# A change to a kernel

A Trainium2 kernel in raw Bass. Each change is traced through the code before it is run; then its result is given, and at the end why.

## The inputs

From the reference program:

~~~python
kernel_name = 'mk_decoder_postln_d2_seqx_r8_3d9e60'
~~~

The reference program's inputs, by name, type and shape:

~~~text
x: float32 [4, 256, 256]
ctx_2048: float32 [4, 256, 256]
L0_attn_Wq: float32 [256, 2048]
L0_attn_Wk: float32 [256, 2048]
L0_attn_Wv: float32 [256, 2048]
L0_attn_Wo: float32 [2048, 256]
L0_xattn_decay: float32 [1, 16, 1]
L0_ffn_norm_w: float32 [256]
L0_ffn_gate_w: float32 [32, 256]
L0_ffn_w13: float32 [32, 256, 256]
L0_ffn_w2: float32 [32, 128, 256]
L0_ffn_shared_gate_w: float32 [256, 128]
L0_ffn_shared_up_w: float32 [256, 128]
L0_ffn_shared_down_w: float32 [128, 256]
L1_attn_w_q: float32 [256, 2048]
L1_attn_w_kv: float32 [256, 1024]
L1_attn_w_dense: float32 [2048, 256]
L1_xattn_Wi: float32 [768, 16]
L1_xattn_bi: float32 [16]
L1_xattn_Wf: float32 [768, 16]
L1_xattn_bf: float32 [16]
L1_xattn_ln_scale: float32 [256]
L1_ffn_gate_weight: float32 [64, 256]
L1_ffn_inv_mapping: int32 [8, 8]
L1_ffn_mask_up_W: float32 [8, 256, 8]
L1_ffn_gate_W: float32 [8, 176, 256]
L1_ffn_gate_qa: float32 [8, 8, 8, 256]
L1_ffn_gate_qb: float32 [8, 8, 176, 8]
L1_ffn_gate_scale: float32 [8, 176]
L1_ffn_up_W: float32 [8, 176, 256]
L1_ffn_up_qa: float32 [8, 8, 8, 256]
L1_ffn_up_qb: float32 [8, 8, 176, 8]
L1_ffn_up_scale: float32 [8, 176]
L1_ffn_down_W: float32 [8, 256, 176]
L1_ffn_down_qa: float32 [8, 8, 8, 176]
L1_ffn_down_qb: float32 [8, 8, 256, 8]
L1_ffn_down_scale: float32 [8, 256]
L1_ffn_sh_gate_W: float32 [352, 256]
L1_ffn_sh_up_W: float32 [352, 256]
L1_ffn_sh_down_W: float32 [256, 352]
~~~

## The kernel

This version passes the check below. Parts that the changes do not touch are left out, as marked.

~~~python
from contextlib import ExitStack
import concourse.bass as bass
from concourse import mybir
import numpy as np
P = 128
B, S, D = 4, 256, 256
T = B * S
NT = T // P
DC = D // P
QT = S // P
HALF = T // 2
H, HD = 16, 128
CAUSAL = P + S
LN_EPS = 1e-5
# ... lines 15 to 22 left out
AX = mybir.AxisListType.X
# ... lines 24 to 33 left out
    def sb(self, name, shape, dt=F32):
        return self.stack.enter_context(self.nc.sbuf_tensor(name, shape, dt))
# ... lines 36 to 55 left out
class NormState:
    def __init__(self, m, k, tag, t=None, sq=None):
        self.t = t if t is not None else m.sb(f"{tag}_t", [P, NT, D])
        self.sq = sq if sq is not None else m.sb(f"{tag}_sq", [P, 2, D])
        self.sum = m.sb(f"{tag}_sum", [P, NT])
        self.nmean = m.sb(f"{tag}_nmean", [P, NT])
        self.ssq = m.sb(f"{tag}_ssq", [P, NT])
        self.var = m.sb(f"{tag}_var", [P, NT])
        self.rstd = m.sb(f"{tag}_rstd", [P, NT])
# ... lines 65 to 75 left out
    def squares(self, act, tile):
        act.wait_ge(self.centred, tile + 1)
        at_least(act, self.squared, tile - 1)
        act.activation(self.sq[:, tile % 2, :], self.t[:, tile, :], ACT.Square, bias=self.nmean[:, tile:tile + 1],
                       accum_out=self.ssq[:, tile:tile + 1]).then_inc(self.squared, 1)
    def power(self, pool, tile, eps=LN_EPS):
        pool.wait_ge(self.squared, tile + 1)
        pool.tensor_scalar(self.var[:, tile:tile + 1], self.ssq[:, tile:tile + 1], 1.0 / D, eps,
                           ALU.mult, ALU.add).then_inc(self.var_done, 1)
        pool.wait_ge(self.var_done, tile + 1)
        pool.tensor_tensor(self.rstd[:, tile:tile + 1], self.var[:, tile:tile + 1], self.k.minus_half[:, 0:1],
                           ALU.pow).then_inc(self.rstd_done, 1)
    def apply(self, dve, tile):
        dve.wait_ge(self.rstd_done, tile + 1)
        dve.tensor_scalar(self.k.x[:, tile, :], self.t[:, tile, :], self.nmean[:, tile:tile + 1],
                          self.rstd[:, tile:tile + 1], ALU.add, ALU.mult).then_inc(self.normed, 1)
class WideNormState(NormState):
# ... lines 93 to 127 left out
    def squares(self, act, tile):
        act.wait_ge(self.inverted, tile + 1)
        at_least(act, self.squared, tile - 1)
        act.activation(self.sq[:, tile % 2, :], self.t[:, tile, :], ACT.Square, scale=self.inv[:, tile:tile + 1],
                       accum_out=self.ssq[:, tile:tile + 1]).then_inc(self.squared, 1)
    def power(self, pool, tile):
        one = slice(tile, tile + 1)
        def chain(ins):
            self.steps += 1
            ins.then_inc(self.step, 1)
            pool.wait_ge(self.step, self.steps)
        pool.wait_ge(self.prepared, tile + 1)
        pool.wait_ge(self.squared, tile + 1)
        chain(pool.tensor_scalar(self.var[:, one], self.ssq[:, one], 1.0 / D, self.eps_part[:, one], ALU.mult, ALU.add))
        chain(pool.tensor_tensor(self.rstd[:, one], self.var[:, one], self.k.minus_half[:, 0:1], ALU.pow))
        chain(pool.tensor_scalar(self.ok[:, one], self.reach2[:, one], self.ssq[:, one], 1.0, ALU.mult, ALU.is_lt))
        chain(pool.tensor_tensor(self.factor[:, one], self.rstd[:, one], self.ok[:, one], ALU.mult))
        pool.tensor_tensor(self.scaled[:, one], self.factor[:, one], self.inv[:, one], ALU.mult
                           ).then_inc(self.rstd_done, 1)
# ... lines 147 to 150 left out
class Attend:
    PROBS = 4
    TURN, MIX, KEEP = 2, 3, 4
    def __init__(self, m, k, tag, spare):
# ... lines 155 to 157 left out
        self.nmax = m.sb(f"{tag}_nmax", [P, self.PROBS, QT])
        self.total = m.sb(f"{tag}_total", [P, self.PROBS, QT])
        self.rtotal = m.sb(f"{tag}_rtotal", [P, self.PROBS, QT])
# ... lines 161 to 231 left out
def layer0_attention(nc, k, I):
    with ExitStack() as stack:
# ... lines 234 to 268 left out
        with nc.Block() as block:
# ... lines 270 to 339 left out
            def _(dve):
                def rotate_in(h, c):
# ... lines 342 to 347 left out
                    dve.tensor_tensor(by_cos[:, r, :].rearrange("p (b s) -> p b s", b=2),
                                      proj_ps[:, c % 2, :].rearrange("p (b s) -> p b s", b=2),
                                      cos[:, None, :].to_broadcast([P, 2, S]), ALU.mult)
# ... lines 351 to 363 left out
                dve.tensor_tensor(k.cT[:, :, :], k.cT[:, :, :], k.cT[:, :, :], ALU.mult).then_inc(squared, 1)
                dve.wait_ge(squared, 1)
                for c in range(DC):
                    for b in range(B):
                        dve.tensor_tensor_scan(k.cT[:, c, b * S:(b + 1) * S], k.decay[:, c:c + 1].to_broadcast([P, S]),
                                               k.cT[:, c, b * S:(b + 1) * S], 0.0, ALU.mult, ALU.add)
# ... lines 370 to 382 left out
            def _(pool):
                def rotate(h, c, par):
# ... lines 385 to 389 left out
                    pool.tensor_tensor(by_sin[:, r2, :].rearrange("p (b s) -> p b s", b=2),
                                       swapped[:, r, :].rearrange("p (b s) -> p b s", b=2),
                                       sin[:, None, :].to_broadcast([P, 2, S]), ALU.mult).then_inc(sin_done, 1)
# ... lines 393 to 413 left out
            def _(act):
# ... lines 415 to 436 left out
                for i in range(ZERO_DMAS):
                    act.dma_start(k.slots[i * P * rows:(i + 1) * P * rows, :].rearrange("(p r) d -> p (r d)", p=P),
                                  k.zeros[:, None, :].to_broadcast([P, rows * D // k.zeros.shape[1], k.zeros.shape[1]])
# ... lines 440 to 464 left out
def layer0_tail(nc, k, I):
    PAIRS = NT // 2
    with ExitStack() as stack:
# ... lines 468 to 510 left out
        with nc.Block() as block:
            @block.tensor
            def _(pe):
                for t2 in range(PAIRS):
                    at_least(pe, r_kept, t2 - 1)
                    for i in range(2):
                        for c in range(DC):
                            last = pe.transpose(turn_ps[:, t2 % 2, i * D + c * P:i * D + (c + 1) * P],
                                                k.cT[:, c, (2 * t2 + i) * P:(2 * t2 + i + 1) * P], k.ident[:, :])
# ... lines 520 to 531 left out
                def logits(g):
                    pe.wait_ge(k.hT_ready, 2 * g + 2)
                    at_least(pe, centred, g)
                    for t in (2 * g, 2 * g + 1):
                        for c in range(DC):
                            last = pe.matmul(logit_ps[:, t * E0:(t + 1) * E0], k.hT[:, c, t * P:(t + 1) * P],
                                             k.gate_w[:, c, :], start=c == 0, stop=c == DC - 1)
                    last.then_inc(logits_done, 1)
# ... lines 540 to 547 left out
                def shared_up(half):
                    pe.wait_ge(k.hT_ready, 4 * half + 4)
                    at_least(pe, act_done, half)
                    for j in range(2):
                        for c in range(DC):
                            last = pe.matmul(up_ps[:, j, :], k.sh_up[:, c, j * I0:(j + 1) * I0],
                                             k.hT[:, c, half * HALF:(half + 1) * HALF], start=c == 0, stop=c == DC - 1)
                    last.then_inc(up_done, 1)
                for t in range(NT):
                    at_least(pe, ln_a.summed, t - 1)
                    for h in range(H):
                        if h == 4 and t >= 4 and t % 2 == 0:
                            logits((t - 4) // 2)
# ... lines 561 to 567 left out
                shared_up(0)
                logits(2)
# ... lines 570 to 572 left out
                logits(3)
                count(3)
                shared_up(1)
# ... lines 576 to 585 left out
            def _(dve):
# ... lines 587 to 607 left out
                def centre(g):
# ... lines 609 to 612 left out
                    dve.tensor_tensor(logit[:, ts, :], these, nmax[:, ts, None].to_broadcast([P, 2, E0]), ALU.add
                                      ).then_inc(centred, 1)
                def choose(g):
                    ts = slice(2 * g, 2 * g + 2)
                    dve.wait_ge(scored, g + 1)
                    for t in (2 * g, 2 * g + 1):
                        last = dve.max(top[:, t, :], score[:, t, :])
                    chain(last)
                    for t in (2 * g, 2 * g + 1):
                        last = dve.max_index(top_at[:, t, :], top[:, t, :], score[:, t, :])
                    chain(last)
                    chain(dve.tensor_copy(expert[:, ts, :], top_at[:, ts, 0:TOP0]))
                    chain(dve.tensor_tensor(chosen[:, ts, :, :],
                                            k.iota_e[:, None, None, :].to_broadcast([P, 2, TOP0, E0]),
                                            expert[:, ts, :, None].to_broadcast([P, 2, TOP0, E0]), ALU.is_equal))
                    with nc.allow_low_precision("0 and 1"):
                        dve.tensor_reduce(mask[:, ts, :], chosen[:, ts, :, :].rearrange("p t k e -> p t e k"), AX,
                                          ALU.add).then_inc(masked, 1)
                    dve.tensor_scalar(base[:, ts, :], expert[:, ts, :], float(CAP), None, ALU.mult)
                    chain(dve.tensor_reduce(total[:, ts], top[:, ts, 0:TOP0], AX, ALU.add))
                    chain(dve.reciprocal(rtotal[:, ts], total[:, ts]))
                    dve.tensor_tensor(k.weight[:, ts, :], top[:, ts, 0:TOP0],
                                      rtotal[:, ts, None].to_broadcast([P, 2, TOP0]), ALU.mult)
# ... lines 636 to 651 left out
                for t in range(NT + 1):
# ... lines 653 to 662 left out
                    if t >= 3 and t % 2:
                        centre((t - 3) // 2)
                        choose((t - 3) // 2)
                centre(3)
                choose(3)
# ... lines 668 to 715 left out
            def _(pool):
# ... lines 717 to 722 left out
                for t in range(NT + 1):
                    if t < NT:
                        ln_a.power(pool, t)
                    if t >= 5:
                        scatter(t - 5, (2, 3))
                    if t >= 1:
# ... lines 729 to 733 left out
                        pool.tensor_tensor(rrstd[:, u:u + 1], rvar[:, u:u + 1], k.minus_half[:, 0:1], ALU.pow
# ... lines 735 to 739 left out
                    if t < NT:
                        ln_b.power(pool, t)
# ... lines 742 to 957 left out
def layer1_loads(sp, k, I):
    sp.dma_start(k.wo1[:, :, :], I["L1_attn_w_dense"].rearrange("(h p) d -> p h d", p=P)).then_inc(k.wo1_in, 16)
    for c in range(DC):
        sp.dma_start(k.cT[:, c, :], I["ctxT"][c * P:(c + 1) * P, :]).then_inc(k.ctx1_in, 16)
    for dst, name in k.loads1:
        sp.dma_start(dst, I[name]).then_inc(k.ctx1_in, 16)
def layer1_attention(nc, k, I):
    UNITS = B * H
    STEPS = 2 * H
    with ExitStack() as stack:
# ... lines 968 to 999 left out
        with nc.Block() as block:
# ... lines 1001 to 1017 left out
            def _(pool):
# ... lines 1019 to 1029 left out
                ln.power(pool, 0)
                gather(2)
                ln.power(pool, 1)
                gather(3)
                ln.power(pool, 2)
                cut_low(0)
                cut_low(1)
                ln.power(pool, 3)
# ... lines 1038 to 1041 left out
                ln.power(pool, 4)
# ... lines 1043 to 1046 left out
                ln.power(pool, 5)
                cut_low(6)
                cut_low(7)
                ln.power(pool, 6)
                cut_low(8)
                cut_low(9)
                ln.power(pool, 7)
# ... lines 1054 to 1156 left out
            def _(act):
                def keep(kind, which):
# ... lines 1159 to 1161 left out
                    if kind == "x":
# ... lines 1163 to 1165 left out
                        done = act.activation(x_p.h[:, :, cells], both, ACT.Copy)
                    elif kind == "v":
                        done = act.activation(v[:, which, :], from_, ACT.Copy)
                    elif kind == "k":
                        half, g = divmod(which, GROUPS)
                        done = act.activation(kT[:, g, half * HALF:(half + 1) * HALF], from_, ACT.Copy)
                    else:
                        done = act.activation(q[:, which % 2, :], from_, ACT.Copy, scale=HD ** -0.5)
                    done.then_inc(job_kept, 1)
# ... lines 1175 to 1202 left out
def layer1_project(nc, k, I):
    with ExitStack() as stack:
# ... lines 1205 to 1211 left out
        with nc.Block() as block:
# ... lines 1213 to 1220 left out
            def high(act):
# ... lines 1222 to 1224 left out
                for c in range(DC):
                    act.activation(k.c_p.h[:, c, :], k.cT[:, c, :], ACT.Copy).then_inc(c_high, 1)
            @block.vector
            def _(dve):
                for c in range(DC):
                    dve.wait_ge(c_high, c + 1)
                    dve.tensor_tensor(k.c_p.l[:, c, :], k.cT[:, c, :], k.c_p.h[:, c, :], ALU.subtract
# ... lines 1232 to 1242 left out
            def _(pool):
                for t in range(NT):
                    ln.power(pool, t)
            norm_tail(block, k, ln, turn_ps, turned, project, act_first=high)
LH, LW = 16, 16
STACKS = LH // 2
# ... lines 1249 to 1252 left out
GROUPS_B = LH // GROUP
NQ = QT * LH
# ... lines 1255 to 1257 left out
def layer1_gates(nc, k, I):
    with ExitStack() as stack:
# ... lines 1260 to 1286 left out
        with nc.Block() as block:
            @block.tensor
            def _(pe):
                pe.wait_ge(k.ctx1_in, k.ctx1_loads)
                pe.wait_ge(k.xT_ready, k.xT_count)
                for ps, w in ((f_ps, k.w_f), (i_ps, k.w_i)):
                    for b in range(B):
                        for c in range(GATE_K):
                            moving = k.xT if c < DC else k.cT
# ... lines 1296 to 1311 left out
                for n, (rows, done) in enumerate(((g, g_done), (least, least_done))):
                    pe.wait_ge(done, 1)
                    for s in range(QT):
# ... lines 1315 to 1318 left out
            def _(act):
# ... lines 1320 to 1327 left out
                act.activation(e[:, :], mag[:, :], ACT.Exp, scale=-1.0).then_inc(e_done, 1)
# ... lines 1329 to 1337 left out
            def _(dve):
# ... lines 1339 to 1349 left out
                chain(dve.tensor_tensor_scan(F[:, :], k.ones[:, 0:1].to_broadcast([P, S]), logf[:, :], 0.0, ALU.mult,
# ... lines 1351 to 1355 left out
                chain(dve.tensor_tensor_scan(M[:, :], k.ones[:, 0:1].to_broadcast([P, S]), g[:, :], -1e38, ALU.mult,
# ... lines 1357 to 1379 left out
            def _(sp):
                sp.wait_ge(nM_done, 1)
                sp.wait_ge(v_zero, 1)
                for b in range(B):
                    for i in range(3):
                        sp.dma_start(k.nM_rows[i * ROWS:i * ROWS + LH, b, :], parts[b * ROWS:b * ROWS + LH, i, :]
                                     ).then_inc(k.nM_in, 16)
                sp.dma_start(k.gate_w1, I["gate1_wT"].rearrange("(c p) e -> p c e", p=P)).then_inc(k.sh1_in, 16)
                sp.dma_start(k.sh1_up, I["shared1_up"].rearrange("(c p) e -> p c e", p=P)).then_inc(k.sh1_in, 16)
                sp.dma_start(k.sh1_down, I["shared1_down"].rearrange("(c p) e -> p c e", p=P)).then_inc(k.sh1_in, 16)
                sp.wait_ge(k.nM_in, 16 * B * 3)
class HeadNorm:
    STEPS = 12
# ... lines 1393 to 1403 stand in the diff
        self.var_done = m.sem("hn_var_done")
# ... lines 1405 to 1420 stand in the diff
            done = dve.scalar_tensor_tensor(self.rnorm[:, :, :], self.raw[:, :, :, LW], -1.0, self.raw[:, :, :, LW],
                                            ALU.mult, ALU.max)
        elif i == 1:
            done = dve.tensor_tensor(self.norm[:, :, :], self.rnorm[:, :, :], k.least[:, :, heads], ALU.max)
        elif i == 2:
            done = dve.tensor_scalar(self.normed[:, :, :], self.norm[:, :, :], 1e-6, None, ALU.add)
        elif i == 3:
            done = dve.reciprocal(self.rnorm[:, :, :], self.normed[:, :, :])
        elif i == 4:
            dve.tensor_tensor(self.hv, self.raw[:, :, :, 0:LW],
                              self.rnorm[:, :, :, None].to_broadcast([P, QT, LH, LW]), ALU.mult
                              ).then_inc(self.h_read, 1)
            dve.wait_ge(self.h_read, b + 1)
            done = dve.tensor_reduce(self.by_head(self.hsum), self.hv, AX, ALU.add)
# ... lines 1435 to 1452 stand in the diff
                                     k.head_scale[:, None, :].to_broadcast([P, QT, D]), ALU.mult)
        self.steps += 1
        done.then_inc(self.step, 1)
    def residual(self, dve, t):
        k, ln = self.k, self.k.ln_e
        dve.wait_ge(self.step, self.steps)
        dve.scalar_tensor_tensor(k.h[:, t, :], k.h[:, t, :], 1.0, k.x[:, t, :], ALU.mult, ALU.add,
                                 accum_out=ln.sum[:, t:t + 1]).then_inc(ln.summed, 1)
        ln.mean(dve, t)
class TokenTurn:
    def __init__(self, k, m, tag, banks, first):
        self.k, self.banks, self.first = k, banks, first
# ... lines 1465 to 1482 left out
def layer1_lstm(nc, k, I):
    Z_RING, QK_RING = 2, 4
    DECS = 6
    STRIP = 4 * LW
    with ExitStack() as stack:
        m = Memory(nc, stack)
        hn, ln = k.hn, k.ln_e
        dec = m.sb("l_dec", [P, DECS, CAUSAL])
        C = k.wo1[:, 0:12, :].rearrange("p a d -> p (a d)").rearrange("p (r s) -> p r s", r=2 * GROUP)
        v_b = m.sb("l_v_b", [P, QT, LH, VW])
        hT = m.sb("l_hT", [P, 2, S])
        g_b = m.sb("l_g_b", [P, 2, QT, LH])
# ... lines 1495 to 1509 left out
        hT_kept = m.sem("l_hT_kept")
        turned = m.sem("l_turned")
        AT_HEAD = {9: (0, 1, 2, 3), 10: (4,), 11: (5, 6), 12: (7,), 13: (8,), 14: (9,)}
        with nc.Block() as block:
            @block.gpsimd
            def _(pool):
                pool.memset(v_b[:, :, :, :], 0.0).then_inc(v_clear, 1)
                pool.wait_ge(v_clear, 1)
                pool.memset(v_b[:, :, :, LW:LW + 1], 1.0).then_inc(v_ones, 1)
                hn.power(pool, 0)
                ln.power(pool, 0)
                ln.power(pool, 1)
# ... lines 1522 to 1528 stand in the diff
                def exponents(n):
                    if n >= LH * B:
                        return
                    b, h = n // LH, n % LH
                    at_least(pe, exped, n - Z_RING + 1)
                    z = z_ps[:, n % Z_RING, :]
                    pe.matmul(z.rearrange("p (a s) -> p a s", a=2)[:, :, 0:P], k.ident_bf[:, :],
                              k.after_bf[:, :].rearrange("p (a s) -> p a s", a=2), start=True, stop=False,
                              skip_group_check=True)
                    pe.matmul(z[:, 0:CAUSAL], k.sel[:, h, :], k.nM_rows[:, b, :], start=False, stop=True,
                              skip_group_check=True).then_inc(z_done, 1)
                def products(n):
                    if n >= LH * B:
                        return
                    at_least(pe, C_done, n + 2 - QK_RING)
                    b, c = n // LH, n % LH // 2
# ... lines 1545 to 1565 left out
                def turn(G):
                    pe.wait_ge(hT_kept, G + 1)
                    at_least(pe, hn.raw_kept, G)
                    for q in range(QT):
# ... lines 1570 to 1574 left out
                for n in range(LH * B):
# ... lines 1576 to 1586 left out
                pe.wait_ge(exped, LH * B)
# ... lines 1588 to 1592 left out
            def _(act):
# ... lines 1594 to 1597 left out
                def keep_raw(G):
                    b, g = divmod(G, GROUPS_B)
                    act.wait_ge(turned, G + 1)
                    if g == 0:
                        at_least(act, hn.h_read, b)
                    act.activation(hn.raw[:, :, GROUP * g:GROUP * (g + 1), :],
                                   turn_ps[:, 0:S].rearrange("p (q i w) -> p q i w", q=QT, i=GROUP), ACT.Copy
                                   ).then_inc(hn.raw_kept, 1)
                for n in range(LH * B):
                    b, h = n // LH, n % LH
                    if n % LH == 0:
# ... lines 1609 to 1631 left out
            def _(dve):
                def fetch(b):
                    at_least(dve, exped, LH * (b - 1))
                    dve.tensor_copy(g_b[:, b % 2], k.g_tok[:, :, ROWS * b:ROWS * b + LH]).then_inc(batch_ready, 1)
                def values(b):
                    dve.tensor_copy(v_b[:, :, :, 0:LW], k.c_tok[:, QT * b:QT * (b + 1), :].rearrange(
                        "p q (h w) -> p q h w", h=LH)).then_inc(v_ready, 1)
# ... lines 1639 to 1641 left out
                for n in range(LH * B):
                    b, i = divmod(n, LH)
# ... lines 1644 to 1650 left out
                    if b > 0:
# ... lines 1652 to 1654 left out
                        for j in AT_HEAD.get(i, ()):
                            hn.do(dve, b - 1, j)
                    if b > 1:
                        if i == 6:
                            for j in (10, 11):
                                hn.do(dve, b - 2, j)
                        elif i in (7, 8):
                            hn.residual(dve, 2 * (b - 2) + i - 7)
# ... lines 1663 to 1675 left out
def layer1_route(nc, k, I):
    with ExitStack() as stack:
        m = Memory(nc, stack)
        hn, ln = k.hn, k.ln_e
# ... lines 1680 to 1734 left out
        with nc.Block() as block:
            @block.sync
            def _(sp):
                sp.dma_start(inv_i[:, :], I["inv_mapping"].to_broadcast([P, E1])).then_inc(loaded, 16)
                k.ew.load(sp, 0)
                k.ew.load(sp, 1)
            @block.tensor
            def _(pe):
                x_base = k.xT_count - NT
                def logits(half, ts):
                    pe.wait_ge(k.xT_ready, x_base + ts[-1] + 1)
                    for t in ts:
                        for c in range(DC):
                            last = pe.matmul(route_ps[half][:, t % HT * E1:(t % HT + 1) * E1], k.xT[:, c, t * P:(t + 1) * P],
                                             k.gate_w1[:, c, :], start=c == 0, stop=c == DC - 1)
                    if ts[-1] % HT == HT - 1:
                        last.then_inc(logits_done, 1)
                def shared_up(n):
                    half, i = divmod(n, SH_TILES)
                    at_least(pe, act_done, n - 1)
                    for j in range(2):
                        for c in range(DC):
                            last = pe.matmul(up_ps[:, 2 * (n % 2) + j, :],
                                             sh_up[:, c, j * SH + i * P:j * SH + (i + 1) * P],
                                             k.xT[:, c, halves(half)], start=c == 0, stop=c == DC - 1)
                    last.then_inc(up_done, 1)
# ... lines 1761 to 1777 left out
                def turn_soft(half):
                    pe.wait_ge(soft_again, half + 1)
                    if half == 0:
                        pe.wait_ge(k.xT_ready, x_base + NT)
                    else:
                        pe.wait_ge(dense_kept, 2)
                    for side in range(2):
                        for t in range(HT * half, HT * (half + 1)):
                            last = pe.transpose(soft_ps[side][0:3 * SIDE, t % HT * P:(t % HT + 1) * P],
                                                soft[:, t, side].rearrange("p a s -> p (a s)"), k.ident[:, :])
                        last.then_inc(soft_turned, 1)
                def shared_down(half):
                    pe.wait_ge(act_done, SH_TILES * (half + 1))
                    for t in range(HT * half, HT * (half + 1)):
                        for i in range(SH_TILES):
                            last = pe.matmul(down_ps[:, t % HT // 2, t % 2 * D:(t % 2 + 1) * D],
                                             act_sh[:, i, t * P:(t + 1) * P], sh_down[:, i, :], start=i == 0,
                                             stop=i == SH_TILES - 1)
                        if t % 2:
                            last.then_inc(down_done, 1)
                pe.wait_ge(k.sh1_in, 16 * 3)
# ... lines 1799 to 1814 stand in the diff
                shared_up(4)
# ... lines 1816 to 1823 stand in the diff
                    at_least(act, act_done, n - 1)
                    act.wait_ge(up_done, n + 1)
                    act.activation(silu[:, n % 2, :], up_ps[:, 2 * (n % 2), :], ACT.Silu).then_inc(silu_done, 1)
                def exp(half):
                    act.wait_ge(centred, half + 1)
                    act.activation(score[:, tiles(half), :], logit[:, tiles(half), :], ACT.Exp).then_inc(exped, 1)
                def keep_dense(half):
                    act.wait_ge(dense_turned, half + 1)
                    act.activation(denseT[:, halves(half)], turn_ps[:, :], ACT.Copy).then_inc(dense_kept, 1)
                def exp_k(half):
                    act.wait_ge(centred_k, half + 1)
                    act.activation(expo[:, tiles(half), :], logit[:, tiles(half), :], ACT.Exp).then_inc(exped_k, 1)
                def soft_copies(half):
                    act.wait_ge(soft_done, half + 1)
                    act.activation(soft[:, tiles(half), :, 1, :], soft[:, tiles(half), :, 0, :], ACT.Copy)
                    act.activation(soft[:, tiles(half), :, 2, :], soft[:, tiles(half), :, 0, :], ACT.Copy
                                   ).then_inc(soft_again, 1)
                def keep_soft(half):
                    for side in range(2):
# ... lines 1843 to 1856 stand in the diff
                exp_k(0)
                tokens.keep(act, 6)
                tokens.keep(act, 7)
# ... lines 1860 to 1868 stand in the diff
                soft_copies(1)
                silus(5)
                keep_soft(1)
            @block.gpsimd
            def _(pool):
                n = [0]
                def chain(ins):
                    n[0] += 1
                    ins.then_inc(pool_step, 1)
# ... lines 1878 to 1883 stand in the diff
                chain(pool.tensor_copy(inv[:, :], inv_i[:, :]))
                chain(pool.tensor_scalar(neg[:, :], inv[:, :], 0.0, float(E1), ALU.is_lt, ALU.mult))
                chain(pool.tensor_tensor(inv_p[:, :], inv[:, :], neg[:, :], ALU.add))
# ... lines 1887 to 1896 stand in the diff
            def _(dve):
                n = [0]
                def chain(ins):
                    n[0] += 1
                    ins.then_inc(step, 1)
                    dve.wait_ge(step, n[0])
                def activate(n):
                    half, i = divmod(n, SH_TILES)
                    dve.wait_ge(silu_done, n + 1)
                    dve.tensor_tensor(act_sh[:, i, halves(half)], silu[:, n % 2, :],
                                      up_ps[:, 2 * (n % 2) + 1, :], ALU.mult).then_inc(act_done, 1)
                def routed(half):
                    return route_ps[half][:, 0:HT * E1].rearrange("p (t e) -> p t e", t=HT)
                def by_expert(a):
                    return a.rearrange("p t (f m) -> p t f m", f=F1)
                def centre(half):
# ... lines 1913 to 1915 left out
                    dve.tensor_tensor(logit[:, ts, :], routed(half), nmax[:, ts, None].to_broadcast([P, HT, E1]),
                                      ALU.add).then_inc(centred, 1)
                def choose(half):
                    ts = tiles(half)
                    dve.wait_ge(exped, half + 1)
                    for t in range(HT * half, HT * (half + 1)):
                        dve.max(top[:, t, :], score[:, t, :])
                    chain(dve.tensor_reduce(total[:, ts], score[:, ts, :], AX, ALU.add))
                    dve.memset(top[:, ts, TOP1:8], -1.0)
                    chain(dve.reciprocal(rtotal[:, ts], total[:, ts]))
                    dve.wait_ge(spared, 1)
                    dve.tensor_tensor(expo[:, ts, :], score[:, ts, :], rtotal[:, ts, None].to_broadcast([P, HT, E1]),
                                      ALU.mult)
                    for t in range(HT * half, HT * (half + 1)):
                        last = dve.match_replace(rest[:, t, :], top[:, t, :], scores[:, t, :], -1.0)
                    chain(last)
                    dve.wait_ge(cleared, 1)
                    dve.scalar_tensor_tensor(dense[:, ts, 0:E1], left[:, ts, :], 0.0, expo[:, ts, :], ALU.is_lt, ALU.mult
                                             ).then_inc(dense_done, 1)
                def mask(half):
# ... lines 1936 to 1940 left out
                    dve.tensor_tensor(by_expert(logit[:, ts, :]), by_expert(hit[:, ts, :]),
                                      nmax_k[:, ts, :, None].to_broadcast([P, HT, F1, K1]), ALU.add
                                      ).then_inc(centred_k, 1)
                    dve.tensor_reduce(k.scalar[:, ts, :], by_expert(routed(half)), AX, ALU.add)
                def soften(half):
# ... lines 1946 to 1949 left out
                    dve.tensor_tensor(soft[:, ts, :, 0, :].rearrange("p t s (f m) -> p t s f m", f=F1 // 2),
                                      expo[:, ts, :].rearrange("p t (s f m) -> p t s f m", s=2, f=F1 // 2),
                                      rtotal_k[:, ts, :].rearrange("p t (s f) -> p t s f", s=2)[:, :, :, :, None
                                                                   ].to_broadcast([P, HT, 2, F1 // 2, K1]), ALU.mult
                                      ).then_inc(soft_done, 1)
                def soft_rest(half):
                    for side in range(2):
                        cells = k.softT[side][SIDE:2 * SIDE, halves(half)]
                        dve.wait_ge(soft_high, 2 * half + side + 1)
                        dve.tensor_tensor(cells, soft_ps[side][SIDE:2 * SIDE, :], cells, ALU.subtract
                                          ).then_inc(soft_low, 1)
                def shared_sum(half):
                    for t2 in range(2 * half, 2 * half + 2):
                        dve.wait_ge(down_done, t2 + 1)
                        dve.tensor_tensor(k.y[:, 2 * t2:2 * t2 + 2, :].rearrange("p t d -> p (t d)"),
# ... lines 1965 to 1982 stand in the diff
                hn.residual(dve, 7)
                activate(2)
                mask(0)
                ln.apply(dve, 6)
                ln.apply(dve, 7)
# ... lines 1988 to 2002 stand in the diff
class ExpertWeights:
    def __init__(self, m, k, I):
        self.I = I
        self.up_w = m.sb("m_up_w", [P, 2, DC, AT + P])
        self.lora_w = m.sb("m_lora_w", [P, 2, AT])
        self.up_scale = m.sb("m_up_scale", [P, 2, AT])
        self.down_w = m.sb("m_down_w", [P, 2, 2, D])
        self.down_scale = m.sb("m_down_scale", [P, 2, D])
        self.dqa_w = m.sb("m_dqa_w", [P, 2, 2, P])
        self.mu_w = m.sb("m_mu_w", [P, 2, D])
        self.rep_w = m.sb("m_rep_w", [P, 2, P])
        self.lora_s = m.sb("m_lora_s", [P, AT])
# ... lines 2015 to 2032 left out
    def load(self, sp, e):
        r, I = e % 2, self.I
# ... lines 2035 to 2043 left out
        sp.dma_start(self.up_scale[:, r, :], I["up_scale1"][e:e + 1, :].to_broadcast([P, AT])).then_inc(self.w_in[r], 16)
        sp.dma_start(self.down_scale[KR:P, r, :], I["L1_ffn_down_scale"][e:e + 1, :].to_broadcast([KR, D])
# ... lines 2046 to 2048 left out
    def scale(self, pool, e):
        r = e % 2
        pool.wait_ge(self.w_in[r], 16 * LOADS1 * (e // 2 + 1))
        pool.wait_ge(self.ones_in, 1)
        at_least(pool, self.w_low, PIECES1 * e)
        pool.tensor_tensor(self.lora_s[:, :], self.lora_w[:, r, :], self.up_scale[:, r, :], ALU.mult)
        pool.tensor_tensor(self.down_s[:, :], self.down_w[:, r, 1, :], self.down_scale[:, r, :], ALU.mult
                           ).then_inc(self.scaled, 1)
# ... lines 2057 to 2078 left out
def layer1_experts(nc, k, I):
    with ExitStack() as stack:
        m = Memory(nc, stack)
        ew = k.ew
        up, lora, down, dqa, mu, rep = ew.up, ew.lora, ew.down, ew.dqa, ew.mu, ew.rep
        w_low = ew.w_low
# ... lines 2085 to 2114 left out
        with nc.Block() as block:
            @block.sync
            def _(sp):
                for e in range(2, F1):
                    ew.load(sp, e)
            @block.gpsimd
            def _(pool):
                pool.memset(act1[:, :], 0.0).then_inc(cleared, 1)
                for e in range(1, F1):
                    ew.scale(pool, e)
                    for piece in range(PIECES1):
                        ew.low(pool, e, piece)
# ... lines 2127 to 2203 left out
            def _(act):
# ... lines 2205 to 2215 left out
                ew.high(act, 1, 0)
# ... lines 2217 to 2221 left out
                for n in range(N):
# ... lines 2223 to 2237 left out
                    if n % 2 and n // 2 + 2 < F1:
                        ew.high(act, n // 2 + 2, 0)
                    elif n % 2 == 0 and n // 2 + 1 < F1:
                        at_least(act, down_done, 2 * n)
                        for piece in range(1, PIECES1):
                            ew.high(act, n // 2 + 1, piece)
# ... lines 2244 to 2305 left out
def layer1_last_norm(nc, k, O):
    with ExitStack() as stack:
# ... lines 2308 to 2311 left out
        with nc.Block() as block:
# ... lines 2313 to 2327 left out
            def _(pool):
                for t in range(NT):
                    ln.power(pool, t)
# ... lines 2331 to 2336 left out
def layer1(nc, k, I, O):
# ... lines 2338 to 2345 left out
    with ExitStack() as stack:
        m = Memory(nc, stack)
        k.g_tok = m.sb("g_tok", [P, QT, P])
        k.nM_rows = m.sb("nM_rows", [P, B, CAUSAL], BF16)
        k.sel = m.sb("sel", [P, LH, P], BF16)
# ... lines 2351 to 2357 left out
    with ExitStack() as stack:
# ... lines 2359 to 2361 left out
        k.ew = ExpertWeights(m, k, I)
# ... lines 2363 to 2383 left out
def constants1():
    sel = np.zeros((P, LH, P), mybir.dt.np(BF16))
    for h in range(LH):
        sel[h:3 * ROWS:ROWS, h] = 1.0
    spread = np.zeros((P, 2, 2, 4, P), np.float32)
    for row in range(P):
        for c in range(4):
            feature = c * 2 * LW + row // (4 * LW) * LW + row % LW
            spread[feature, 0, row // (2 * LW) % 2, c, row] = 1.0
            spread[feature, 1, row // LW % 2, c, row] = LW ** -0.5
# ... lines 2394 to 2399 left out
    after = np.where(np.arange(P)[:, None] > np.arange(P)[None, :], -1e30, 0.0)
# ... lines 2401 to 2403 left out
def layouts1(a):
    c = np.ascontiguousarray
    z = lambda *s: np.zeros(s, np.float32)
    def gate_rows(w):
        w = np.concatenate([w, z(3 * D, ROWS - LH)], 1)
        return c(w.reshape(GATE_K, P, ROWS).transpose(1, 0, 2))
    def gate_bias(v):
        return np.tile(np.concatenate([v, z(ROWS - LH)]), B)[:, None]
# ... lines 2412 to 2438 left out
def load_inputs(nc, k, I):
# ... lines 2440 to 2443 left out
    with nc.Block() as block:
# ... lines 2445 to 2453 left out
        def _(dve):
            dve.memset(k.minus_half[:, :], -0.5)
            dve.memset(k.zeros[:, :], 0.0).then_inc(k.zeros_ready, 1)
def load_rest(sp, k, I):
# ... lines 2458 to 2460 left out
    for c in range(DC):
        sp.dma_start(k.cT[:, c, :], I["ctxT"][c * P:(c + 1) * P, :]).then_inc(k.ctx_loaded, 16)
# ... lines 2463 to 2465 left out
    sp.dma_start(k.sh_up[:, :, :], I["shared_up"].rearrange("(c p) e -> p c e", p=P)).then_inc(k.consts, 16)
    sp.dma_start(k.x[:, :, :], I["x"].rearrange("b (t p) d -> p (b t) d", p=P)).then_inc(k.x_tok_loaded, 16)
    sp.dma_start(k.wo[:, :, :], I["L0_attn_Wo"].rearrange("(h p) d -> p h d", p=P)).then_inc(k.wo0_in, 16)
def build(nc, I, O):
    with ExitStack() as stack:
# ... lines 2471 to 2474 left out
        k.cT = m.sb("cT", [P, DC, T])
# ... lines 2476 to 2491 left out
        k.minus_half = m.sb("minus_half", [P, 1])
# ... lines 2493 to 2520 left out
        k.least = m.sb("least", [P, QT, P])
        k.hn = HeadNorm(m, k)
        k.ln_e = NormState(m, k, "ln_e", k.h, k.cT[:, 1, 0:2 * D].rearrange("p (a d) -> p a d", a=2))
# ... lines 2524 to 2532 left out
def constants():
# ... lines 2534 to 2537 left out
    scale = np.float32(1.0 / np.sqrt(HD))
    mask = np.tile(np.where(np.arange(P)[None, :] > np.arange(P)[:, None], -1e30, 0.0), (1, 2))
    return {"ident": np.eye(P, dtype=np.float32), "ident_bf": np.eye(P).astype(mybir.dt.np(BF16)),
            "mask_bf": mask.astype(mybir.dt.np(BF16)), "cos_q": cos * scale, "cos_k": cos, "sin_q": sin * scale,
# ... lines 2542 to 2544 left out
def layouts(a):
    c = np.ascontiguousarray
    return {"xT": c(a["x"].reshape(T, D).T), "ctxT": c(a["ctx_2048"].reshape(T, D).T),
            "decay": c(np.repeat(a["L0_xattn_decay"].reshape(H), D // H).reshape(DC, P).T),
            "norm_w": np.tile(a["L0_ffn_norm_w"], (P, 1)), "gate_wT": c(a["L0_ffn_gate_w"].T),
            "shared_up": np.concatenate([a["L0_ffn_shared_gate_w"], a["L0_ffn_shared_up_w"]], 1)}
USED = ("L0_attn_Wk", "L0_attn_Wo", "L0_attn_Wq", "L0_attn_Wv", "L0_ffn_shared_down_w", "L0_ffn_w13", "L0_ffn_w2",
# ... lines 2552 to 2555 left out
        "shared_up", "sin_k", "sin_q", "spread", "up1", "up_scale1", "w_f", "w_i", "x", "xT")
# ... lines 2557 to 2565 left out
    arrays, I = {}, {}
# ... lines 2567 to 2569 left out
        I[name] = nc.dram_tensor(f"in_{name}_dram", v.shape, mybir.dt.from_np(v.dtype), kind="ExternalInput").ap()
# ... lines 2571 to 2576 left out
~~~

## The check

Each version is built for the chip and then run in the instruction-level simulator with its race detector on. The run must end, and the outputs must be finite and agree with the reference within bounds. A version can fail by a data race, a semaphore race, a deadlock, NaN or inf, wrong values, a read of memory that it has not written, or a refusal by the build. The simulator fills memory that was never written with NaN and refuses most reads of bytes that still belong to an earlier tile.

## Change 1, to the kernel above

~~~diff
--- before.py
+++ after.py
@@ -1393,11 +1393,12 @@
     def __init__(self, m, k):
         self.k = k
         self.raw = k.cT[:, 0, :].rearrange("p (q h w) -> p q h w", q=QT, h=LH)
-        self.hv, self.hc, self.sq, self.hs = (k.y[:, 2 * i:2 * i + 2, :].rearrange("p q (h w) -> p q h w", h=LH)
-                                              for i in range(4))
+        self.hv, hc0, self.sq, self.hs = (k.y[:, 2 * i:2 * i + 2, :].rearrange("p q (h w) -> p q h w", h=LH)
+                                          for i in range(4))
+        self.hc = [hc0, k.cT[:, 1, 2 * D:4 * D].rearrange("p (q h w) -> p q h w", q=QT, h=LH)]
         self.norm, self.normed, self.rnorm = (m.sb(f"hn_{n}", [P, QT, LH]) for n in ("norm", "normed", "rnorm"))
-        self.hsum, self.nmu, self.ssq, self.var, self.rstd = (m.sb(f"hn_{n}", [P, NQ]) for n in
-                                                              ("hsum", "nmu", "ssq", "var", "rstd"))
+        self.hsum, self.nmu, self.ssq = (m.sb(f"hn_{n}", [P, NQ]) for n in ("hsum", "nmu", "ssq"))
+        self.var, self.rstd = (m.sb(f"hn_{n}", [P, 2, NQ]) for n in ("var", "rstd"))
         self.raw_kept = m.sem("hn_raw_kept")
         self.h_read = m.sem("hn_h_read")
         self.step = m.sem("hn_step")
@@ -1405,16 +1406,17 @@
         self.rstd_done = m.sem("hn_rstd_done")
         self.steps = 0
     def wide(self, a):
-        return a[:, :].rearrange("p (q h) -> p q h", q=QT)[:, :, :, None].to_broadcast([P, QT, LH, LW])
+        return self.by_head(a)[:, :, :, None].to_broadcast([P, QT, LH, LW])
     def by_head(self, a):
         return a[:, :].rearrange("p (q h) -> p q h", q=QT)
     def power(self, pool, b):
         pool.wait_ge(self.var_done, b + 1)
-        pool.tensor_tensor(self.rstd[:, :], self.var[:, :], self.k.minus_half[:, 0:1].to_broadcast([P, NQ]), ALU.pow
+        pool.tensor_tensor(self.rstd[:, b % 2, :], self.var[:, b % 2, :], self.k.minus_half[:, 0:1].to_broadcast([P, NQ]), ALU.pow
                            ).then_inc(self.rstd_done, 1)
     def do(self, dve, b, i):
         k = self.k
         heads = slice(ROWS * b, ROWS * b + LH)
+        hc, var, rstd = self.hc[b % 2], self.var[:, b % 2, :], self.rstd[:, b % 2, :]
         at_least(dve, self.step, self.steps)
         if i == 0:
             dve.wait_ge(self.raw_kept, GROUPS_B * (b + 1))
@@ -1435,18 +1437,18 @@
         elif i == 5:
             done = dve.tensor_scalar(self.nmu[:, :], self.hsum[:, :], -1.0 / LW, None, ALU.mult)
         elif i == 6:
-            done = dve.tensor_tensor(self.hc, self.hv, self.wide(self.nmu), ALU.add)
+            done = dve.tensor_tensor(hc, self.hv, self.wide(self.nmu), ALU.add)
         elif i == 7:
-            done = dve.tensor_tensor(self.sq, self.hc, self.hc, ALU.mult)
+            done = dve.tensor_tensor(self.sq, hc, hc, ALU.mult)
         elif i == 8:
             done = dve.tensor_reduce(self.by_head(self.ssq), self.sq, AX, ALU.add)
         elif i == 9:
-            dve.tensor_scalar(self.var[:, :], self.ssq[:, :], 1.0 / LW, 1e-6, ALU.mult, ALU.add
+            dve.tensor_scalar(var, self.ssq[:, :], 1.0 / LW, 1e-6, ALU.mult, ALU.add
                               ).then_inc(self.var_done, 1)
             return
         elif i == 10:
             dve.wait_ge(self.rstd_done, b + 1)
-            done = dve.tensor_tensor(self.hs, self.hc, self.wide(self.rstd), ALU.mult)
+            done = dve.tensor_tensor(self.hs, hc, self.wide(rstd), ALU.mult)
         else:
             done = dve.tensor_tensor(k.h[:, QT * b:QT * (b + 1), :],
                                      self.hs.rearrange("p q h w -> p q (h w)"),
@@ -1522,7 +1524,6 @@
                 hn.power(pool, 1)
                 ln.power(pool, 2)
                 ln.power(pool, 3)
-                hn.power(pool, 2)
             @block.tensor
             def _(pe):
                 pe.wait_ge(k.sel_in, 16 * 2)
@@ -1799,16 +1800,15 @@
                 logits(0, (0, 1, 2, 3))
                 shared_up(0)
                 shared_up(1)
+                shared_up(2)
                 tokens.turn(pe, 4)
                 tokens.turn(pe, 5)
-                shared_up(2)
-                logits(1, (4, 5))
                 turn_dense(0)
                 map_dense(0)
+                shared_down(0)
                 tokens.turn(pe, 6)
                 tokens.turn(pe, 7)
-                shared_down(0)
-                logits(1, (6, 7))
+                logits(1, (4, 5, 6, 7))
                 shared_up(3)
                 turn_soft(0)
                 pe.wait_ge(down_read, 2)
@@ -1816,8 +1816,8 @@
                 turn_dense(1)
                 map_dense(1)
                 shared_up(5)
+                turn_soft(1)
                 shared_down(1)
-                turn_soft(1)
             @block.scalar
             def _(act):
                 def silus(n):
@@ -1843,14 +1843,14 @@
                         act.wait_ge(soft_turned, 2 * half + side + 1)
                         act.activation(k.softT[side][:, halves(half)], soft_ps[side][0:3 * SIDE, :], ACT.Copy
                                        ).then_inc(soft_high, 1)
+                silus(0)
                 ln.squares(act, 4)
                 ln.squares(act, 5)
-                silus(0)
                 silus(1)
                 exp(0)
+                silus(2)
                 tokens.keep(act, 4)
                 tokens.keep(act, 5)
-                silus(2)
                 keep_dense(0)
                 ln.squares(act, 6)
                 ln.squares(act, 7)
@@ -1860,9 +1860,9 @@
                 soft_copies(0)
                 exp(1)
                 silus(3)
+                keep_soft(0)
                 for piece in range(PIECES1):
                     k.ew.high(act, 0, piece)
-                keep_soft(0)
                 silus(4)
                 keep_dense(1)
                 exp_k(1)
@@ -1878,6 +1878,8 @@
                     pool.wait_ge(pool_step, n[0])
                 pool.memset(scores[:, :, E1:], -1.0).then_inc(spared, 1)
                 pool.memset(dense[:, :, E1:P], 0.0).then_inc(cleared, 1)
+                hn.power(pool, B - 2)
+                hn.power(pool, B - 1)
                 ln.power(pool, 4)
                 ln.power(pool, 5)
                 pool.wait_ge(loaded, N_LOADS)
@@ -1887,10 +1889,9 @@
                 chain(pool.tensor_scalar(inv_lo[:, :], inv_p[:, :], 0.0, float(E1 - 1), ALU.max, ALU.min))
                 pool.tensor_scalar(pick[:, :], inv_lo[:, :], k.iota_p[:, 0:1], None, ALU.is_equal).then_inc(pick_done, 1)
                 k.ew.ones(pool)
-                hn.power(pool, B - 1)
-                k.ew.scale(pool, 0)
                 ln.power(pool, 6)
                 ln.power(pool, 7)
+                k.ew.scale(pool, 0)
                 for piece in range(PIECES1):
                     k.ew.low(pool, 0, piece)
             @block.vector
@@ -1965,18 +1966,18 @@
                                           down_ps[:, t2 % 2, :],
                                           k.x[:, 2 * t2:2 * t2 + 2, :].rearrange("p t d -> p (t d)"), ALU.add
                                           ).then_inc(down_read, 1)
+                for i in range(10):
+                    hn.do(dve, B - 1, i)
                 hn.do(dve, B - 2, 10)
                 hn.do(dve, B - 2, 11)
                 hn.residual(dve, 4)
                 hn.residual(dve, 5)
-                for i in range(10):
-                    hn.do(dve, B - 1, i)
                 activate(0)
                 centre(0)
+                activate(1)
+                choose(0)
                 ln.apply(dve, 4)
                 ln.apply(dve, 5)
-                activate(1)
-                choose(0)
                 hn.do(dve, B - 1, 10)
                 hn.do(dve, B - 1, 11)
                 hn.residual(dve, 6)
@@ -1988,15 +1989,15 @@
                 soften(0)
                 shared_sum(0)
                 centre(1)
+                choose(1)
                 activate(3)
-                choose(1)
                 soft_rest(0)
                 activate(4)
                 mask(1)
                 soften(1)
                 activate(5)
+                soft_rest(1)
                 shared_sum(1)
-                soft_rest(1)
 GU = 3
 AT = GU * P
 LOADS1 = 8
~~~

### Trace

1. The diff, hunk by hunk.
   - `HeadNorm.__init__`: `hc` becomes a pair, `hc0` (`k.y[:, 2:4, :]`) and `k.cT[:, 1, 2 * D:4 * D]`; `var` and `rstd` become `[P, 2, NQ]`.
   - `wide`, `power`, `do`: index by `b % 2`; `wide` goes through `by_head`.
   - `layer1_lstm` pool: `hn.power(pool, 2)` removed.
   - `layer1_route` PE: `shared_up(2)`, `shared_down(0)` and `turn_soft(1)` move earlier; the two late `logits` calls merge into `(4, 5, 6, 7)`.
   - Scalar: `silus(0)`, `silus(2)` and `keep_soft(0)` move earlier.
   - Pool: `hn.power(B - 2)` and `hn.power(B - 1)` stand near the top; `ew.scale(0)` moves after `ln.power(7)`.
   - Vector: steps 0 to 9 of batch 3 go before steps 10 and 11 of batch 2; `choose` and `soft_rest(1)` move earlier.

2. Shapes of the new operands. `cT` is `[P, 2, 1024]`, and columns 512 to 1023 give 512 = 2·16·16, as `q h w` needs. `raw` lies in `cT[:, 0, :]` and `ln_e.sq` takes `cT[:, 1, 0:512]`, so the new half overlaps neither. `self.rstd[:, b % 2, :]` is `[P, 32]`, and `by_head` splits it as 2·16. Pool's `pow` still works on SBUF. Growth is 2·32·4 = 256 bytes per partition.

3. Who else holds `cT[:, 1, 512:1024]`? `layer1_gates` has PE read `k.cT` in an earlier block, before the LSTM block. The printed LSTM and route lines touch `cT` only through `hn.raw`, `ln.sq` and the new view. Step 6 of batch 1 writes that view before step 7 reads it, so no unwritten bytes are read. Several declarations are left out, and nothing rests on them.

4. Can batch 3 destroy batch 2 before its step 10? Batch 2 keeps `hc[0]`, `var[0]` and `rstd[0]`; batch 3 uses index 1. Steps 0 to 9 of batch 3 write `rnorm`, `norm`, `normed`, `hv`, `hsum`, `nmu`, `hc[1]`, `sq`, `ssq` and `var[1]`. Step 10 of batch 2 reads `hc[0]` and `rstd[0]`, and step 11 reads `hs`. None is overwritten. This is the reason for doubling the buffers, and the doubling is complete.

5. Earlier reuse of index 1. Step 6 of batch 3 writes `hc[1]`, last read by step 10 of batch 1; `at_least(dve, self.step, self.steps)` stands before every step and covers it. `var[1]` was read by `power(1)`, and step 10 of batch 1 waited for `rstd_done` ≥ 2. `power(3)` writes `rstd[1]` after `var_done` ≥ 4, which follows that step 10. Index 0 between batches 0 and 2 is covered alike.

6. Counts of `var_done` and `rstd_done`. `AT_HEAD` gives step 9 of batch 2 at b = 3, i = 14, so `var_done` is 3 when the LSTM block ends. The LSTM pool now gives `rstd_done` = 2, and its vector code asks for at most 2 there (batch `b - 2` ≤ 1). In the route, `power(2)` waits for 3, already met, and raises `rstd_done` to 3. `power(3)` waits for 4, which vector reaches after ten steps needing no pool result. Could the wait for 3 be met by `power(3)` alone? Both increments come from pool; the Trainium skill's TensorE page calls the GPSIMD queue strict FIFO per core, and an instruction completes when all cores are done, so the third count is `power(2)`'s.

7. Hang check, first part. PE runs `shared_up(0)`, `(1)`, `(2)`; the third needs `act_done` ≥ 1. Scalar's `silus(0)` needs only `up_done` 1, and vector then does `activate(0)`. `residual(4)` and `(5)` precede that and feed `squares(4)` and `(5)`. `silus(1)` follows them, `centre(0)` allows `exp(0)`, then `activate(1)` and `choose(0)` run. `silus(2)` needs `up_done` 3 and `act_done` 1, both independent of token 4. `apply(4)` needs `ln.power(4)`, which pool reaches after `power(3)`. No cycle.

8. Hang check, second part. `shared_down(0)` stands before `turn(6)` and needs `act_done` 3 if `SH_TILES` is 3, as six `shared_up` calls over two halves show. Vector reaches `activate(2)` after `residual(7)`, before `mask(0)` and `apply(6)`, so nothing there needs token 6. `ln.power(6)` needs `squares(6)`, after `keep_dense(0)`, which `choose(0)` feeds. `choose(1)` before `activate(3)` needs `exp(1)`, which stands before `silus(3)`. `keep_soft(0)` needs `turn_soft(0)`, which needs `soft_copies(0)`, issued earlier. At the end `soft_rest(1)` needs `keep_soft(1)`, fed by `turn_soft(1)`, which no longer sits behind `shared_down(1)`. All ends.

9. PSUM under the new PE order. `shared_up(2)` writes the banks of n = 0 after `act_done` ≥ 1, which follows both reads. `turn_soft(1)` lost `act_done` ≥ 6 ahead of it. Does it still follow the readers of `soft_ps`? It waits for `soft_again` ≥ 2; `soft_copies(1)` stands after `keep_soft(0)` on scalar and waits for `soft_done` 2 from `soften(1)`, after `soft_rest(0)` on vector. The skill states strict FIFO for those two queues. That closes.

10. The removed `logits(1, (4, 5))` carried `xT_ready` ≥ `x_base + 6` ahead of `turn_dense(0)`. If `turn_ps` shares a token bank, that wait protected tokens 4 and 5 until kept. The body of `turn_dense` and the bank assignment are left out. `turn_soft` restates such waits itself (`xT_ready`, `dense_kept`), though other PE calls already imply them. No printed line shows a conflict. The merged `logits` still increments once at t = 7, and its sequential groups each finish before the next clears bits.

11. `k.y` in `shared_sum`: `shared_sum(0)` overwrites `hv` and `hc0`, and `shared_sum(1)` overwrites `sq` and `hs`; all head-norm steps precede both on vector. Moving `ew.scale(0)` only delays scalar's `high` pieces.

12. Weighing. Data, counts and waits close on printed lines. The riskiest new access is batch 3's early run over head-norm state, closed by the `b % 2` buffers and by `var_done` ≥ 4. The remaining doubt is the unseen `turn_dense`. The version is expected to pass.

Verdict before the run: it passes the check (chance of passing: 83 in 100).

### Result

The version passed the check.

## Why change 1 passed

A near version failed with a data race:

~~~text
RaceCondition: Single-core race (core 0)
WRITE(hn_var) without proper synchronization with prior op READ(hn_var) which is Pool instruction #414, but this WRITE is only synchronized with Pool instructions through #411.
Prior Instruction I-9208 :  PL TensorTensor wait:S[hn_var_done]>=3 out=[dt.float32@hn_rstd_set:[[32, 128], [1, 32]]] in=[dt.float32@hn_var_set:[[32, 128], [1, 32]], dt.float32@minus_half_set:[[1, 128], [0, 32]]] op=AluOpType.pow  update:S[hn_rstd_done]++1
[cut]
~~~

From that version to this one:

~~~diff
--- before.py
+++ after.py
@@ -1394,9 +1394,10 @@
         self.k = k
         self.raw = k.cT[:, 0, :].rearrange("p (q h w) -> p q h w", q=QT, h=LH)
-        self.hv, self.hc, self.sq, self.hs = (k.y[:, 2 * i:2 * i + 2, :].rearrange("p q (h w) -> p q h w", h=LH)
-                                              for i in range(4))
+        self.hv, hc0, self.sq, self.hs = (k.y[:, 2 * i:2 * i + 2, :].rearrange("p q (h w) -> p q h w", h=LH)
+                                          for i in range(4))
+        self.hc = [hc0, k.cT[:, 1, 2 * D:4 * D].rearrange("p (q h w) -> p q h w", q=QT, h=LH)]
         self.norm, self.normed, self.rnorm = (m.sb(f"hn_{n}", [P, QT, LH]) for n in ("norm", "normed", "rnorm"))
-        self.hsum, self.nmu, self.ssq, self.var, self.rstd = (m.sb(f"hn_{n}", [P, NQ]) for n in
-                                                              ("hsum", "nmu", "ssq", "var", "rstd"))
+        self.hsum, self.nmu, self.ssq = (m.sb(f"hn_{n}", [P, NQ]) for n in ("hsum", "nmu", "ssq"))
+        self.var, self.rstd = (m.sb(f"hn_{n}", [P, 2, NQ]) for n in ("var", "rstd"))
         self.raw_kept = m.sem("hn_raw_kept")
         self.h_read = m.sem("hn_h_read")
@@ -1406,14 +1407,15 @@
         self.steps = 0
     def wide(self, a):
-        return a[:, :].rearrange("p (q h) -> p q h", q=QT)[:, :, :, None].to_broadcast([P, QT, LH, LW])
+        return self.by_head(a)[:, :, :, None].to_broadcast([P, QT, LH, LW])
     def by_head(self, a):
         return a[:, :].rearrange("p (q h) -> p q h", q=QT)
     def power(self, pool, b):
         pool.wait_ge(self.var_done, b + 1)
-        pool.tensor_tensor(self.rstd[:, :], self.var[:, :], self.k.minus_half[:, 0:1].to_broadcast([P, NQ]), ALU.pow
+        pool.tensor_tensor(self.rstd[:, b % 2, :], self.var[:, b % 2, :], self.k.minus_half[:, 0:1].to_broadcast([P, NQ]), ALU.pow
                            ).then_inc(self.rstd_done, 1)
     def do(self, dve, b, i):
         k = self.k
         heads = slice(ROWS * b, ROWS * b + LH)
+        hc, var, rstd = self.hc[b % 2], self.var[:, b % 2, :], self.rstd[:, b % 2, :]
         at_least(dve, self.step, self.steps)
         if i == 0:
@@ -1436,16 +1438,16 @@
             done = dve.tensor_scalar(self.nmu[:, :], self.hsum[:, :], -1.0 / LW, None, ALU.mult)
         elif i == 6:
-            done = dve.tensor_tensor(self.hc, self.hv, self.wide(self.nmu), ALU.add)
+            done = dve.tensor_tensor(hc, self.hv, self.wide(self.nmu), ALU.add)
         elif i == 7:
-            done = dve.tensor_tensor(self.sq, self.hc, self.hc, ALU.mult)
+            done = dve.tensor_tensor(self.sq, hc, hc, ALU.mult)
         elif i == 8:
             done = dve.tensor_reduce(self.by_head(self.ssq), self.sq, AX, ALU.add)
         elif i == 9:
-            dve.tensor_scalar(self.var[:, :], self.ssq[:, :], 1.0 / LW, 1e-6, ALU.mult, ALU.add
+            dve.tensor_scalar(var, self.ssq[:, :], 1.0 / LW, 1e-6, ALU.mult, ALU.add
                               ).then_inc(self.var_done, 1)
             return
         elif i == 10:
             dve.wait_ge(self.rstd_done, b + 1)
-            done = dve.tensor_tensor(self.hs, self.hc, self.wide(self.rstd), ALU.mult)
+            done = dve.tensor_tensor(self.hs, hc, self.wide(rstd), ALU.mult)
         else:
             done = dve.tensor_tensor(k.h[:, QT * b:QT * (b + 1), :],
~~~

The easiest place to break was the vector run `for i in range(10): hn.do(dve, B - 1, i)`, now placed before `hn.do(dve, B - 2, 10)`. In the old order, batch 2's step 10 waited on `rstd_done` for 3, so Pool's `power` for batch 2 had read `var` before batch 3's step 9 wrote it. The new order takes that wait away from in front of the write. The double buffer replaces it: `var, rstd = self.var[:, b % 2, :], self.rstd[:, b % 2, :]` gives batch 2 index 0 and batch 3 index 1.

The near version had one `var`. Its message names the Pool TensorTensor with `wait:S[hn_var_done]>=3`, which is `power` of batch 2, as the prior reader of `hn_var`. The message does not print the unsynchronized writer. In the printed code only step 9 writes `var`, and the wait for 3 puts the writes of batches 0 to 2 before that read, so the writer is batch 3's step 9.

`hc` needs its second copy too, since step 6 of batch 3 would overwrite what step 10 of batch 2 reads; a run of that alone: not run. Index 1 of `var` is free because batch 1's step 10 waited for `rstd_done` 2 in the LSTM block. The deciding rule comes from the message: a write must be ordered after an earlier read of the same bytes on another engine.

On a chip. No chip run of this version is shown, and a pass in the simulator leaves that open.

The trace in hindsight. The forecast was right. Step 4 decided it, listing what batch 3's steps write against what batch 2's steps 10 and 11 still read, and step 5 covered the earlier users of index 1. Step 4 did not name the reader in the near version's message, Pool's `power` of batch 2; its remark that batch 2 keeps `var[0]` covers that read. The recount agrees: growth of 256 bytes, `var_done` 3 and `rstd_done` 2 at the end of the LSTM block, and `act_done` 6 for `shared_down(1)`. Step 8 inferred `SH_TILES` from the six `shared_up` calls. Step 10 left the body of `turn_dense` and the bank assignment open; the pass settles that doubt for the simulator only. Step 11's remark that moving `ew.scale(0)` only delays the `high` pieces rests on the left-out bodies of `high` and `low`.

To carry over. When one batch's steps are moved ahead of the previous batch's final steps, list every buffer still to be read by that batch, by another engine included, and check that each has its own copy or a wait that still stands before the write.
